# A change to a kernel

A Trainium2 kernel in raw Bass. Each change is traced through the code before it is run; then its result is given, and at the end why.

## The inputs

From the reference program:

~~~python
kernel_name = 'mk_gnn_preln_d2_gnn_r32_10fe89'
~~~

The reference program's inputs, by name, type and shape:

~~~text
x: float32 [50000, 128]
src: int32 [50000]
dst: int32 [50000]
edge_attr_64: float32 [50000, 64]
L0_gnn_Wq: float32 [128, 128]
L0_gnn_bq: float32 [128]
L0_gnn_Wk: float32 [128, 128]
L0_gnn_bk: float32 [128]
L0_gnn_Wv: float32 [128, 128]
L0_gnn_bv: float32 [128]
L0_gnn_Wskip: float32 [128, 128]
L0_gnn_bskip: float32 [128]
L1_gnn_W_kernel: float32 [128, 256]
L1_gnn_W_bias: float32 [256]
L1_gnn_We_kernel: float32 [64, 128]
L1_gnn_We_bias: float32 [128]
~~~

## The kernel

This version passes the check below. Parts that the changes do not touch are left out, as marked.

~~~python
from contextlib import ExitStack
import numpy as np
import concourse.bass as bass
from concourse import mybir
from concourse.alu_op_type import AluOpType as ALU
F32 = mybir.dt.float32
BF16 = mybir.dt.bfloat16
I32 = mybir.dt.int32
ACT = mybir.ActivationFunctionType
AX_X = mybir.AxisListType.X
N, D, E, HEADS, DE = 50000, 128, 50000, 4, 64
CH = D // HEADS
NODES = 100
TILES = N // NODES
WIN = 128
B = 10
BATCHES = TILES // B
PAIRS = B // 2
BH = B * HEADS
FIRST = PAIRS - 1
EPS = 1e-5
BIG = 3.0e38
SCALE = 1.0 / float(np.sqrt(CH))
ROWS = 125
EROWS = E // ROWS
TG = TILES // ROWS
RSQRT_BITS = float(0x5F3759DF)
NEWTON = 3
N_IDX, N_SEG, N_STAT, N_TILE, N_MID, N_FIN = 4, 3, 4 + 3 * NEWTON, 3 * PAIRS, 4, 4 * PAIRS
N_OUT = 3 * PAIRS
STAT_STEPS = N_STAT + 1
T_DVE = (STAT_STEPS + 8, STAT_STEPS + 6)
T_ACT = (3, 2)
T_PE = (2, 2)
C_DVE = (STAT_STEPS + 16, STAT_STEPS + 4)
C_ACT = (4, 2)
C_PE = (5, 2)
NEVER = 2.0 * TILES
class Batch:
    def __init__(self, off, i=None):
        self.off, self.i = off, i
    def plus(self, n):
        return Batch(self.off + n, self.i)
# ... lines 44 to 49 left out
    def count(self, per, n):
        return self.off * per + n if self.known else self.i * (2 * per) + (self.off * per + n)
    def half(self, per, n):
        return (self.off // 2) * per + n if self.known else self.i * per + ((self.off // 2) * per + n)
def wait(eng, sem, value):
    if isinstance(value, int) and value <= 0:
        return
    eng.wait_ge(sem, value)
def pairs_ahead(k, j):
    return k.plus(j // PAIRS), j % PAIRS
def exists(k):
    return not k.known or 0 <= k.off < BATCHES
def steps(eng, body, first, last):
    inner = first + 3
    rounds = (last - 2 - inner) // 2
    for n in range(first, inner):
        body(Batch(n))
    with eng.Fori(0, rounds) as i:
        for n in (inner, inner + 1):
            body(Batch(n, i))
    for n in range(inner + 2 * rounds, last + 1):
        body(Batch(n))
def build(nc, x, edges, ea, Wq, bq, Wk, bk, Wv, bv, Ws, bs, W1, b1, We, be, out):
    x1 = nc.dram_tensor("x1_rows", (N, D), F32, kind="Internal").ap()
    starts_dram = nc.dram_tensor("window_starts", (2 * TG, ROWS), I32, kind="Internal").ap()
    with ExitStack() as ctx:
        def sb(name, shape, dt=F32):
            return ctx.enter_context(nc.sbuf_tensor("sb_" + name, shape, dt))
        def bank(name):
            return ctx.enter_context(nc.psum_tensor("ps_" + name, [128, 512], F32))
        def sem(name):
            return ctx.enter_context(nc.semaphore(name))
# ... lines 82 to 87 left out
        w0 = sb("w0", [128, 4, D])
# ... lines 89 to 100 left out
        cmp1 = sb("cmp1", [ROWS, TG, EROWS])
# ... lines 102 to 115 left out
        unsorted = sb("unsorted", [1, 3])
        tile_no = sb("tile_no", [1, TILES])
        zeros = sb("zeros", [1, TILES])
        run_len = sb("run_len", [1, TILES])
        is_long = sb("is_long", [1, TILES])
        later = sb("later", [1, TILES])
        later_min = sb("later_min", [1, TILES])
        chunk_lo = sb("chunk_lo", [1, TILES])
        chunk_hi = sb("chunk_hi", [1, TILES])
        long_count_f = sb("long_count_f", [1, 1])
# ... lines 126 to 162 left out
        shift = sb("shift", [128, 2, 2 * B])
        hn = sb("hn", [NODES, 2, 2, D])
        hs = sb("hs", [128, 2, 2, D])
        hT = sb("hT", [128, 2, 2, 2, 128])
        qkv = sb("qkv", [128, 2, B, 3 * D])
        prod = sb("prod", [128, 2, D])
        alpha = sb("alpha", [128, 2, 128])
# ... lines 170 to 183 left out
        ps_hT, ps_qkv = banks[0:2], banks[2:4]
# ... lines 185 to 200 left out
        list_step = sem("list_step")
# ... lines 202 to 258 left out
        L0, L1 = Layer(0), Layer(1)
# ... lines 260 to 288 left out
        def _(sp):
# ... lines 290 to 316 left out
            def windows(k):
                p = k.par
                wait(sp, L0.idx, k.plus(-2).count(N_IDX, 2))
                sp.wait_ge(starts_in, 16)
                for t in range(B):
                    start = sp.value_load(starts[0:1, bass.ds(k.count(B, t), 1)], min_val=0, max_val=E - WIN)
                    sp.dma_start(rows_i[t:t + 1, p, :],
                                 edges[bass.ds(start, WIN), :].rearrange("(o e) two -> o (e two)", o=1)
                                 ).then_inc(L0.win[p], 16)
            def features(k):
                p = k.par
                wait(sp, L1.agg, k.plus(-2).count(B, B))
                sp.wait_ge(starts_in, 16)
                for t in range(B):
                    start = sp.value_load(starts[0:1, bass.ds(k.count(B, t), 1)], min_val=0, max_val=E - WIN)
                    sp.dma_start(eaw[:, p, t, 0:DE], ea[bass.ds(start, WIN), :]).then_inc(L1.ea[p], 16)
            def nodes(L, k, table, part):
                p = k.par
                first, last = ((0, 2 * FIRST), (2 * FIRST, B))[part]
                wait(sp, L.tile, k.plus(-2).count(N_TILE, 3 * last // 2))
                rows = table[bass.ds(k.count(B * NODES, first * NODES), (last - first) * NODES), :]
                sp.dma_start(xn[:, p, first:last, :], rows.rearrange("(t n) d -> n t d", n=NODES)
                             ).then_inc(L.xn[part][p], 16)
# ... lines 340 to 344 left out
            def step(L, table, to, done, per, k):
                if exists(k.plus(1)):
                    nodes(L, k.plus(1), table, 1)
                    if L is L1:
                        features(k.plus(1))
                if L is L0 and exists(k.plus(3)):
                    windows(k.plus(3))
                if exists(k.plus(2)):
                    nodes(L, k.plus(2), table, 0)
                if exists(k.plus(-1)):
                    store(L, k.plus(-1), to, done, per)
            windows(Batch(0))
            for part in (0, 1):
                nodes(L0, Batch(0), x, part)
            nodes(L0, Batch(1), x, 0)
            windows(Batch(1))
            windows(Batch(2))
            steps(sp, lambda k: step(L0, x, x1, L0.fin, N_FIN, k), 0, BATCHES)
            def long_rows(L, S, table):
                def before(i, tile, n):
                    sp.wait_ge(S.dve_tile, i * T_DVE[S.n])
                    sp.sem_inc(S.go, 1)
                    sp.dma_start(xn[:, 0, 0, :], table[bass.ds(tile * NODES, NODES), :]).then_inc(S.rows, 16)
                return before
# ... lines 369 to 445 left out
        def _(dve):
# ... lines 447 to 499 left out
            dve.wait_ge(bias_step, 3)
            dve.tensor_tensor(bres[:, 1, :], bres[:, 0, :], bpart[:, 1, :], ALU.subtract).then_inc(bias_step, 1)
            dve.wait_ge(bias_step, 4)
            dve.tensor_copy(bpart[:, 2, :], bres[:, 1, :]).then_inc(bias_step, 1)
# ... lines 504 to 506 left out
            def list_long_tiles():
                lo = starts[0:1, TILES:2 * TILES]
                hi = starts[0:1, TILES + 1:2 * TILES + 1]
                dve.wait_ge(starts_in, 16)
                dve.tensor_tensor(run_len[:], hi, starts[0:1, 0:TILES], ALU.subtract)
                dve.tensor_scalar(chunk_lo[:], lo, 1.0 / ROWS, -1.0, ALU.mult, ALU.add)
                dve.tensor_scalar(chunk_hi[:], hi, 1.0 / ROWS, 2.0, ALU.mult, ALU.add)
                dve.wait_ge(falls_summed, 1)
                dve.tensor_scalar(unsorted[:, 0:1], ps_mT[0:1, 0:1], 1.0, None, ALU.min).then_inc(list_step, 1)
                dve.wait_ge(list_step, 4)
                dve.tensor_scalar(unsorted[:, 1:2], unsorted[:, 0:1], -1.0, 1.0, ALU.mult, ALU.add)
                dve.tensor_scalar(unsorted[:, 2:3], unsorted[:, 0:1], float(EROWS), None, ALU.mult)
                dve.tensor_scalar(is_long[:], run_len[:], float(WIN), unsorted[:, 0:1], ALU.is_gt, ALU.max
                                  ).then_inc(list_step, 1)
                dve.wait_ge(list_step, 5)
                dve.tensor_scalar(first_chunk[:], chunk_lo[:], 0.0, unsorted[:, 1:2], ALU.max, ALU.mult)
                dve.tensor_scalar(end_chunk[:], chunk_hi[:], unsorted[:, 2:3], float(EROWS), ALU.max, ALU.min
                                  ).then_inc(list_step, 1)
                dve.tensor_reduce(long_count_f[:], is_long[:], AX_X, ALU.add).then_inc(list_step, 1)
                dve.tensor_scalar(later[:], is_long[:], -NEVER, NEVER, ALU.mult, ALU.add).then_inc(list_step, 1)
                dve.wait_ge(list_step, 8)
                dve.tensor_copy(long_count[:], long_count_f[:]).then_inc(list_step, 1)
                dve.tensor_tensor(later[:], later[:], tile_no[:], ALU.add).then_inc(list_step, 1)
                dve.wait_ge(list_step, 10)
                dve.tensor_tensor_scan(later_min[:, ::-1], zeros[:, ::-1], later[:, ::-1], 2 * NEVER,
                                       ALU.add, ALU.min).then_inc(list_step, 1)
                dve.wait_ge(list_step, 11)
                dve.tensor_scalar(next_long[:], later_min[:], float(TILES - 1), None, ALU.min).then_inc(list_step, 1)
            def idx_rows(k):
                p = k.par
                dve.wait_ge(L0.win[p], k.half(16 * B, 16 * B))
                wait(dve, L0.turned_idx, k.plus(-2).count(1, 1))
                wait(dve, L0.spread, k.plus(-2).count(1, 1))
                pairs = rows_i[:, p, :].rearrange("b (e two) -> b e two", two=2)
                dve.tensor_copy(rows_f[:, p, 0, :], pairs[:, :, 0]).then_inc(L0.idx, 1)
                dve.tensor_scalar(rows_f[:, p, 1, :], pairs[:, :, 1], n0tab[:, bass.ds(k.count(1, 0), 1)], None,
                                  ALU.subtract).then_inc(L0.idx, 1)
            def idx_cols(k):
                dve.wait_ge(L0.turned_idx, k.count(1, 1))
                cols = bass.ds(k.count(B, 0), B)
                dve.tensor_copy(src_all[:, cols], ps_misc[:, 0:B]).then_inc(L0.idx, 1)
                dve.tensor_copy(drel_all[:, cols], ps_misc[:, B:2 * B]).then_inc(L0.idx, 1)
            def gather_cols(L, k):
                dve.wait_ge(L0.idx, k.count(N_IDX, 3))
                wait(dve, L.gat[k.par], k.half(16 * B, 0))
                dve.tensor_scalar(src_idx[:, k.par, :], src_all[:, bass.ds(k.count(B, 0), B)], 0, None, ALU.add
                                  ).then_inc(L.cols, 1)
            def segment_mask(k):
                p = k.par
                dve.wait_ge(L0.spread, k.count(1, 1))
                wait(dve, L0.seg, k.plus(-1).count(N_SEG, N_SEG))
                dve.tensor_copy(drep[:], ps_misc[0:BH, 0:WIN]).then_inc(L0.seg, 1)
                dve.wait_ge(L0.seg, k.count(N_SEG, 1))
                dve.tensor_tensor(dne[:], drep[:, 1:WIN], drep[:, 0:WIN - 1], ALU.not_equal).then_inc(L0.seg, 1)
                dve.wait_ge(L0.seg, k.count(N_SEG, 2))
                dve.tensor_scalar(segm[:, p, 1:WIN], dne[:], -BIG, None, ALU.mult).then_inc(L0.seg, 1)
            def members(L, k, first, last, used):
                p, tiles = k.par, last - first
                dve.wait_ge(L0.idx, k.count(N_IDX, 4))
                wait(dve, L.agg, used)
                dve.tensor_tensor(member[:, p, first:last, :],
                                  drel_all[:, bass.ds(k.count(B, first), tiles)].unsqueeze(2)
                                  .to_broadcast([128, tiles, NODES]),
                                  iota[:].unsqueeze(1).to_broadcast([128, tiles, NODES]), ALU.is_equal
                                  ).then_inc(L.member, 1)
            def source_stats(L, k):
                p = k.par
                dve.wait_ge(L.gat[p], k.half(16 * B, 16 * B))
                wait(dve, L.stat, k.plus(-2).count(N_STAT, 1))
                for t in range(B):
                    ins = dve.bn_stats(st[:, p, B + t, :], xs[:, p, t, :])
                ins.then_inc(L.bn, 1)
            def node_stats(L, k, part):
                p = k.par
                first, last = ((0, 2 * FIRST), (2 * FIRST, B))[part]
                dve.wait_ge(L.xn[part][p], k.half(16, 16))
                if part == 0:
                    wait(dve, L.stat, k.plus(-2).count(N_STAT, 1))
                for t in range(first, last):
                    ins = dve.bn_stats(st[0:NODES, p, t, :], xn[:, p, t, :])
                if part == 1:
                    ins.then_inc(L.bn, 1)
# ... lines 589 to 612 left out
            def stat_step(L, k, n):
                if n == 0:
                    dve.wait_ge(L.bn, k.count(2, 2))
                    wait(dve, L.shift, k.plus(-1).count(1, 1))
                else:
                    dve.wait_ge(L.stat, k.count(N_STAT, n))
                if n == N_STAT - 1:
                    wait(dve, L.relu, k.plus(-2).count(2 * B, 2 * B))
                stat_math(n, k.par, slice(0, 2 * B)).then_inc(L.shift if n == N_STAT else L.stat, 1)
            def all_stats(L, k):
                source_stats(L, k)
                node_stats(L, k, 0)
                node_stats(L, k, 1)
                for n in range(N_STAT + 1):
                    stat_step(L, k, n)
# ... lines 628 to 636 left out
            def below_max(k):
                p = k.par
                dve.wait_ge(L0.maxT, k.count(1, 1))
                wait(dve, L0.exp, k.plus(-1).count(1, 1))
                dve.tensor_tensor(dl[:], alpha[:, p, 0:BH], ps_misc[:, 0:BH], ALU.subtract).then_inc(L0.mid, 1)
            def weigh(k):
                p = k.par
                dve.wait_ge(L0.exp, k.count(1, 1))
                wait(dve, L0.agg, k.plus(-2).count(PAIRS, PAIRS))
                split = dict(h=HEADS)
                dve.tensor_tensor(vw[:, p, :, 0:D].rearrange("e t (h c) -> e t h c", **split),
                                  qkv[:, p, :, 2 * D:3 * D].rearrange("e t (h c) -> e t h c", **split),
                                  vw[:, p, :, D:D + HEADS].unsqueeze(3).to_broadcast([128, B, HEADS, CH]),
                                  ALU.mult).then_inc(L0.mid, 1)
            def pair_scores(k, j):
                p = k.par
                dve.wait_ge(L0.dv, k.count(PAIRS, j + 1))
                dve.wait_ge(L0.qkv_sb, k.count(B, 2 * j + 2))
                wait(dve, L0.tile, k.count(N_TILE, 3 * j))
                t2 = slice(2 * j, 2 * j + 2)
                dve.tensor_tensor(prod[:], ps_dv[:, 2 * D:4 * D].rearrange("e (t c) -> e t c", t=2),
                                  qkv[:, p, t2, D:2 * D], ALU.mult).then_inc(L0.tile, 1)
                if j == 0:
                    wait(dve, L0.fin, k.plus(-2).count(N_FIN, N_FIN))
                dve.tensor_tensor(xsk[:, p, t2, :], xn[:, p, t2, :],
                                  ps_dv[0:NODES, 0:2 * D].rearrange("e (t c) -> e t c", t=2), ALU.add
                                  ).then_inc(L0.tile, 1)
                dve.wait_ge(L0.tile, k.count(N_TILE, 3 * j + 1))
                if j == 0:
                    wait(dve, L0.mid, k.plus(-2).count(N_MID, 3))
                dve.tensor_reduce(alpha[:, p, 2 * HEADS * j:2 * HEADS * (j + 1)],
                                  prod[:].rearrange("e t (h c) -> e (t h) c", h=HEADS), AX_X, ALU.add
                                  ).then_inc(L0.tile, 1)
            def out_step(k, j, n):
                p = k.par
                t2 = slice(2 * j, 2 * j + 2)
                a = ps_pair[j % 2][0:NODES, 0:2 * (D + 4)].rearrange("n (t c) -> n t c", t=2)
                if n == 0:
                    dve.wait_ge(L0.agg, k.count(PAIRS, j + 1))
                wait(dve, L0.fin, k.count(N_FIN, 4 * j + n))
                if n == 0:
                    dve.tensor_scalar(den[:], a[:, :, D:D + HEADS], 1e-16, None, ALU.add).then_inc(L0.fin, 1)
                elif n == 1:
                    dve.reciprocal(rden[:], den[:]).then_inc(L0.fin, 1)
                elif n == 2:
                    dve.tensor_tensor(att[:].rearrange("n t (h c) -> n t h c", h=HEADS),
                                      a[:, :, 0:D].rearrange("n t (h c) -> n t h c", h=HEADS),
                                      rden[:].unsqueeze(3).to_broadcast([NODES, 2, HEADS, CH]), ALU.mult
                                      ).then_inc(L0.fin, 1)
                else:
                    if j == 0:
                        wait(dve, L0.stored[p], k.half(16, 0))
                        dve.wait_ge(L0.tile, k.count(N_TILE, N_TILE))
                    dve.tensor_tensor(xo[:, p, t2, :], att[:], xsk[:, p, t2, :], ALU.add).then_inc(L0.fin, 1)
            def step0(k):
                this, prev, nxt, nxt2 = (exists(k.plus(n)) for n in (0, -1, 1, 2))
                def out_and_stats(j, first):
                    for n in range(4):
                        if prev:
                            out_step(k.plus(-1), j, n)
                        if nxt and first is not None and first + n <= N_STAT:
                            stat_step(L0, k.plus(1), first + n)
                if this:
                    segment_mask(k)
                if nxt2:
                    idx_rows(k.plus(2))
                if prev:
                    pair_scores(k.plus(-1), PAIRS - 1)
                if nxt2:
                    idx_cols(k.plus(2))
                    gather_cols(L0, k.plus(2))
                if nxt:
                    node_stats(L0, k.plus(1), 0)
                if prev:
                    segment_max(k.plus(-1))
                if nxt:
                    node_stats(L0, k.plus(1), 1)
                    stat_step(L0, k.plus(1), 0)
                if this:
                    pair_scores(k, 0)
                if nxt:
                    stat_step(L0, k.plus(1), 1)
                if prev:
                    below_max(k.plus(-1))
                if nxt:
                    for n in (2, 3):
                        stat_step(L0, k.plus(1), n)
                if prev:
                    weigh(k.plus(-1))
                if nxt:
                    stat_step(L0, k.plus(1), 4)
                if this:
                    pair_scores(k, 1)
                out_and_stats(0, 5)
                for n in range(9, STAT_STEPS):
                    if nxt:
                        stat_step(L0, k.plus(1), n)
                    if this and n == 10:
                        pair_scores(k, 2)
                out_and_stats(1, None)
                out_and_stats(2, None)
                if this:
                    pair_scores(k, 3)
                if nxt:
                    members(L0, k.plus(1), 0, 6, k.plus(-1).count(PAIRS, 3))
                out_and_stats(3, None)
                out_and_stats(4, None)
                if nxt:
                    members(L0, k.plus(1), 6, B, k.plus(-1).count(PAIRS, PAIRS))
                if nxt2:
                    source_stats(L0, k.plus(2))
            for n in range(2):
                idx_rows(Batch(n))
                idx_cols(Batch(n))
                gather_cols(L0, Batch(n))
            list_long_tiles()
            members(L0, Batch(0), 0, 6, 0)
            members(L0, Batch(0), 6, B, 0)
            all_stats(L0, Batch(0))
            source_stats(L0, Batch(1))
            steps(dve, step0, 0, BATCHES)
            def sum_step(k, j, n):
                p, q = k.par, (k.par * PAIRS + j) % 2
                t2 = slice(2 * j, 2 * j + 2)
                a = ps_self[q][0:NODES, 0:2 * D].rearrange("n (t c) -> n t c", t=2)
                m = ps_msg[q][0:NODES, 0:2 * (D + 4)].rearrange("n (t c) -> n t c", t=2)
                if n == 0:
                    dve.wait_ge(L1.qkv, k.count(B, 2 * j + 2))
                    wait(dve, L1.tile, k.count(N_OUT, 3 * j))
                    dve.tensor_tensor(yself[:], xn[:, p, t2, :], a, ALU.add).then_inc(L1.tile, 1)
                elif n == 1:
                    dve.tensor_scalar(deg[:], m[:, :, D:D + 1], 1.0, None, ALU.max).then_inc(L1.tile, 1)
                else:
                    dve.wait_ge(L1.tile, k.count(N_OUT, 3 * j + 2))
                    if j == 0:
                        wait(dve, L1.stored[p], k.half(16, 0))
                    for t in range(2):
                        ins = dve.scalar_tensor_tensor(xo[:, p, 2 * j + t, :], m[:, t, 0:D], deg[:, t, :],
                                                       yself[:, t, :], ALU.mult, ALU.add)
                    ins.then_inc(L1.tile, 1)
# ... lines 777 to 805 left out
                def before(i, tile, n):
                    base = i * T_DVE[S.n]
                    dve.wait_ge(S.rows, i * 16)
                    dve.bn_stats(st[0:NODES, 0, 0, :], xn[:, 0, 0, :]).then_inc(S.dve_tile, 1)
                    for m in range(STAT_STEPS):
                        dve.wait_ge(S.dve_tile, base + (1 + m))
                        stat_math(m, 0, slice(0, 1)).then_inc(S.dve_tile, 1)
                    dve.memset(acc[:], 0.0).then_inc(S.dve_tile, 1)
                    dve.memset(run_max[:], -BIG).then_inc(S.dve_tile, 1)
                    dve.wait_ge(S.pe_tile, i * T_PE[S.n] + 2)
                    if S is S0:
                        ins = dve.tensor_tensor(xsk[:, 0, 0, :], xn[:, 0, 0, :], ps_dv[0:NODES, 0:D], ALU.add)
                    else:
                        ins = dve.tensor_tensor(yself[:, 0, :], xn[:, 0, 0, :], ps_self[0][0:NODES, 0:D], ALU.add)
                    ins.then_inc(S.dve_tile, 1)
# ... lines 821 to 913 left out
        def _(act):
            def relu_pair(L, k, j, freed_sem, freed):
                p, q = k.par, (k.par * PAIRS + j) % 2
                if j == 0:
                    act.wait_ge(L.shift, k.count(1, 1))
                wait(act, freed_sem, freed)
                for t in range(2):
                    n = 2 * j + t
                    nc.scalar.activation(hn[:, q, t, :], xn[:, p, n, :], ACT.Relu,
                                         scale=rstd[0:NODES, p, n:n + 1], bias=shift[0:NODES, p, n:n + 1]
                                         ).then_inc(L.relu, 1)
                    nc.scalar.activation(hs[:, q, t, :], xs[:, p, n, :], ACT.Relu,
                                         scale=rstd[:, p, B + n:B + n + 1], bias=shift[:, p, B + n:B + n + 1]
                                         ).then_inc(L.relu, 1)
            def copy_hT(k, j):
                q = (k.par * PAIRS + j) % 2
                act.wait_ge(L0.hT, k.count(PAIRS, j + 1))
                wait(act, L0.dv, k.count(PAIRS, j - 1))
                src = ps_hT[q][:, :].rearrange("c (t s n) -> c t s n", t=2, s=2)
                nc.scalar.copy(hT[:, q, :, 0, 0:NODES], src[:, :, 0, 0:NODES])
                nc.scalar.copy(hT[:, q, :, 1, :], src[:, :, 1, :]).then_inc(L0.hT_sb, 1)
            def copy_qkv(k, j):
                p = k.par
                for t in range(2 * j, 2 * j + 2):
                    act.wait_ge(L0.qkv, k.count(B, t + 1))
                    if t == 0:
                        wait(act, L0.mid, k.plus(-2).count(N_MID, 4))
                    nc.scalar.copy(qkv[:, p, t, :], ps_qkv[t % 2][:, 0:3 * D]).then_inc(L0.qkv_sb, 1)
            def copy_memberT(k, g):
                t, n = 4 * g, min(4, B - 4 * g)
                act.wait_ge(L0.mT, k.count(3, g + 1))
                if g == 0:
                    wait(act, L0.dv, k.plus(-2).count(PAIRS, PAIRS))
                nc.scalar.copy(memberT[:, k.par, t:t + n, :],
                               ps_mT[0:NODES, 0:n * WIN].rearrange("n (t e) -> n t e", e=WIN)).then_inc(L0.mT_sb, 1)
            def exps(k):
                p = k.par
                act.wait_ge(L0.mid, k.count(N_MID, 3))
                wait(act, L0.agg, k.plus(-2).count(PAIRS, PAIRS))
                nc.scalar.activation(vw[:, p, :, D:D + HEADS], dl[:].rearrange("e (t h) -> e t h", h=HEADS),
                                     ACT.Exp, scale=SCALE).then_inc(L0.exp, 1)
            def step0(k):
                this, prev = exists(k), exists(k.plus(-1))
                for j in range(PAIRS):
                    ahead, a = pairs_ahead(k, j + 2)
                    if exists(ahead) and (this or a >= 2):
                        relu_pair(L0, ahead, a, L0.hT, ahead.count(PAIRS, a - 1))
                    ahead, a = pairs_ahead(k, j + 1)
                    if exists(ahead) and (this or a >= 1):
                        copy_hT(ahead, a)
                    if this and j == 0:
                        copy_memberT(k, 1)
                    if this:
                        copy_qkv(k, j)
                    if this and j == 0:
                        copy_memberT(k, 2)
                    if prev and j == 1:
                        exps(k.plus(-1))
                if exists(k.plus(1)):
                    copy_memberT(k.plus(1), 0)
# ... lines 974 to 995 left out
                def before(i, tile, n):
                    act.wait_ge(S.dve_tile, i * T_DVE[S.n] + (1 + STAT_STEPS))
                    nc.scalar.activation(hn[:, 0, 0, :], xn[:, 0, 0, :], ACT.Relu, scale=rstd[0:NODES, 0, 0:1],
                                         bias=shift[0:NODES, 0, 0:1]).then_inc(S.act_tile, 1)
                    act.wait_ge(S.pe_tile, i * T_PE[S.n] + 1)
                    nc.scalar.copy(hT[:, 0, 0, 0, 0:NODES], ps_hT[0][:, 0:NODES]).then_inc(S.act_tile, 1)
                    if S is S0:
                        act.wait_ge(S.pe_tile, i * T_PE[0] + 2)
                        nc.scalar.copy(qkv[0:NODES, 0, 0, 0:D], ps_qkv[0][0:NODES, 0:D]).then_inc(S.act_tile, 1)
# ... lines 1005 to 1034 left out
        def _(pe):
# ... lines 1036 to 1040 left out
            nc.tensor.transpose(ps_misc[0:2 * TG, 0:ROWS], st_f[:], ident[0:ROWS, 0:ROWS]).then_inc(starts_turned, 1)
            pe.wait_ge(list_step, 3)
            nc.tensor.matmul(ps_mT[0:1, 0:1], falls_any[:], ones[0:ROWS, 0:1], start=True, stop=True
                             ).then_inc(falls_summed, 1)
# ... lines 1045 to 1049 left out
            def turn_idx(k):
                p = k.par
                pe.wait_ge(L0.idx, k.count(N_IDX, 2))
                wait(pe, L0.idx, k.plus(-1).count(N_IDX, N_IDX))
                wait(pe, L0.seg, k.plus(-2).count(N_SEG, 1))
                wait(pe, L0.mid, k.plus(-4).count(N_MID, 3))
                pe.sem_inc(L0.small_turn, 1)
                nc.tensor.transpose(ps_misc[:, 0:B], rows_f[:, p, 0, :], ident[0:B, 0:B])
                nc.tensor.transpose(ps_misc[:, B:2 * B], rows_f[:, p, 1, :], ident[0:B, 0:B]
                                    ).then_inc(L0.turned_idx, 1)
            def spread_rows(k):
                wait(pe, L0.fin, k.plus(-2).count(N_FIN, 4 * 3 + 3))
                wait(pe, L0.mid, k.plus(-2).count(N_MID, 3))
                pe.wait_ge(L0.idx, k.plus(1).count(N_IDX, N_IDX) if exists(k.plus(1)) else
                           k.count(N_IDX, N_IDX))
                nc.tensor.matmul(ps_misc[0:BH, 0:WIN], rep[:], rows_f[:, k.par, 1, :], start=True, stop=True
                                 ).then_inc(L0.spread, 1)
            def turn_members(k, g):
                p, t = k.par, 4 * g
                if g < 2:
                    pe.wait_ge(L0.member, k.count(2, g + 1))
                wait(pe, L0.mT_sb, k.count(3, g))
                for n in range(min(4, B - t)):
                    last = nc.tensor.transpose(ps_mT[0:NODES, n * WIN:(n + 1) * WIN], member[:, p, t + n, :], ident[:])
                last.then_inc(L0.mT, 1)
            def turn_h(k, j):
                q = (k.par * PAIRS + j) % 2
                pe.wait_ge(L0.relu, k.count(2 * B, 4 * j + 4))
                wait(pe, L0.hT_sb, k.count(PAIRS, j - 1))
                out4 = ps_hT[q][:, :].rearrange("c (t s n) -> c t s n", t=2, s=2)
                for t in range(2):
                    nc.tensor.transpose(out4[:, t, 0, 0:NODES], hn[:, q, t, :], ident[0:NODES, 0:NODES])
                    last = nc.tensor.transpose(out4[:, t, 1, :], hs[:, q, t, :], ident[:])
                last.then_inc(L0.hT, 1)
            def project(k, j):
                q = (k.par * PAIRS + j) % 2
                pe.wait_ge(L0.hT_sb, k.count(PAIRS, j + 1))
                for t in range(2):
                    n = 2 * j + t
                    wait(pe, L0.qkv_sb, k.count(B, n - 1))
                    nc.tensor.matmul(ps_qkv[n % 2][:, 0:D], hT[:, q, t, 0, :], w0[:, 0, :], start=True, stop=False)
                    nc.tensor.matmul(ps_qkv[n % 2][:, 0:D], ones_b[:], bsplit[:, 0:D], start=False, stop=True)
                    kv = ps_qkv[n % 2][:, D:3 * D]
                    nc.tensor.matmul(kv, hT[:, q, t, 1, :], w0[:, 1:3, :].rearrange("c j n -> c (j n)"),
                                     start=True, stop=False)
                    nc.tensor.matmul(kv, ones_b[:], bsplit[:, D:3 * D], start=False, stop=True
                                     ).then_inc(L0.qkv, 1)
            def skip_and_qe(k, j):
                p, q = k.par, (k.par * PAIRS + j) % 2
                pe.wait_ge(L0.qkv_sb, k.count(B, 2 * j + 2))
                if j == 0:
                    pe.wait_ge(L0.mT_sb, k.count(3, 3))
                    wait(pe, L0.tile, k.plus(-1).count(N_TILE, N_TILE))
                else:
                    pe.wait_ge(L0.tile, k.count(N_TILE, 3 * j - 1))
                for t in range(2):
                    sk = ps_dv[:, t * D:(t + 1) * D]
                    nc.tensor.matmul(sk, hT[:, q, t, 0, :], w0[:, 3, :], start=True, stop=False)
                    nc.tensor.matmul(sk, ones_b[:], bsplit[:, 3 * D:4 * D], start=False, stop=True)
                for t in range(2):
                    last = nc.tensor.matmul(ps_dv[:, (2 + t) * D:(3 + t) * D], memberT[:, p, 2 * j + t, :],
                                            qkv[0:NODES, p, 2 * j + t, 0:D], start=True, stop=True)
                last.then_inc(L0.dv, 1)
            def turn_alpha(k):
                if not exists(k.plus(1)):
                    wait(pe, L0.fin, k.plus(-1).count(N_FIN, 4 * 3 + 3))
                pe.wait_ge(L0.tile, k.count(N_TILE, N_TILE))
                pe.wait_ge(L0.seg, k.plus(1).count(N_SEG, 1) if exists(k.plus(1)) else
                           k.count(N_SEG, 1))
                if exists(k.plus(3)):
                    pe.wait_ge(L0.idx, k.plus(3).count(N_IDX, N_IDX))
                nc.tensor.transpose(ps_misc[:, 0:WIN], alpha[:, k.par, :], ident[:]).then_inc(L0.aT, 1)
            def turn_max(k):
                pe.wait_ge(L0.mid, k.count(N_MID, 2))
                pe.sem_inc(L0.small_turn, 1)
                nc.tensor.transpose(ps_misc[:, 0:BH], smax[:], ident[0:BH, 0:BH]).then_inc(L0.maxT, 1)
            def aggregate(k, j):
                p = k.par
                pe.wait_ge(L0.mid, k.count(N_MID, 4))
                wait(pe, L0.fin, k.count(N_FIN, 4 * j - 5 if j > 1 else -1))
                for t in range(2):
                    last = nc.tensor.matmul(ps_pair[j % 2][0:NODES, t * (D + 4):(t + 1) * (D + 4)],
                                            member[:, p, 2 * j + t, :], vw[:, p, 2 * j + t, :],
                                            start=True, stop=True)
                last.then_inc(L0.agg, 1)
            def step0(k):
                this, prev = exists(k), exists(k.plus(-1))
                if this:
                    spread_rows(k)
                for j in range(PAIRS):
                    behind, a = pairs_ahead(k, j - 1)
                    if exists(behind) and (this or j == 0):
                        skip_and_qe(behind, a)
                    if this and j == 0 and exists(k.plus(2)):
                        turn_idx(k.plus(2))
                    ahead, a = pairs_ahead(k, j + 1)
                    if this and exists(ahead):
                        turn_h(ahead, a)
                    if this and j == 0:
                        turn_members(k, 1)
                    if this:
                        project(k, j)
                    if this and j == 0:
                        turn_members(k, 2)
                    if prev:
                        if j == 0:
                            turn_alpha(k.plus(-1))
                        if j == 1:
                            turn_max(k.plus(-1))
                        for n in ((), (), (0,), (1, 2), (3, 4))[j]:
                            aggregate(k.plus(-1), n)
                if exists(k.plus(1)):
                    turn_members(k.plus(1), 0)
            for n in range(2):
                turn_idx(Batch(n))
            turn_h(Batch(0), 0)
            turn_members(Batch(0), 0)
            steps(pe, step0, 0, BATCHES)
            def turn_and_sum(k, t):
                p, q = k.par, (k.par * PAIRS + t // 2) % 2
                pe.wait_ge(L1.relu, k.count(2 * B, 2 * t + 2))
                if t == 0:
                    pe.wait_ge(L1.member, k.count(1, 1))
                    pe.wait_ge(L1.ea[p], k.half(16 * B, 16 * B))
                wait(pe, L1.hT_sb, k.count(B, t - 1))
                ps = ps_t1[t % 2]
                nc.tensor.transpose(ps[:, 0:NODES], hn[:, q, t % 2, :], ident[0:NODES, 0:NODES])
# ... lines 1177 to 1198 left out
                def before(i, tile, n):
                    pe.wait_ge(S.act_tile, i * T_ACT[S.n] + 1)
                    nc.tensor.transpose(ps_hT[0][:, 0:NODES], hn[:, 0, 0, :], ident[0:NODES, 0:NODES]
                                        ).then_inc(S.pe_tile, 1)
                    pe.wait_ge(S.act_tile, i * T_ACT[S.n] + 2)
                    rows = hT[:, 0, 0, 0, 0:NODES]
                    if S is S0:
                        targets = ((ps_qkv[0], w0[:, 0, :], 0), (ps_dv, w0[:, 3, :], 3 * D))
                    else:
                        targets = ((ps_self[0], w1[:, 0:D], 4 * D),)
                    for to, w, b in targets:
                        nc.tensor.matmul(to[0:NODES, 0:D], rows, w, start=True, stop=False)
                        last = nc.tensor.matmul(to[0:NODES, 0:D], ones_b[:, 0:NODES], bsplit[:, b:b + D],
                                                start=False, stop=True)
                    last.then_inc(S.pe_tile, 1)
# ... lines 1214 to 1255 left out
_ORDER = ["x", "edges", "edge_attr_64", "L0_gnn_Wq", "L0_gnn_bq", "L0_gnn_Wk", "L0_gnn_bk", "L0_gnn_Wv", "L0_gnn_bv",
          "L0_gnn_Wskip", "L0_gnn_bskip", "L1_gnn_W_kernel", "L1_gnn_W_bias", "L1_gnn_We_kernel", "L1_gnn_We_bias"]
def kernel(**inputs):
# ... lines 1259 to 1264 left out
    args = [nc.dram_tensor(n, a.shape, mybir.dt.from_np(a.dtype), kind="ExternalInput").ap() for n, a in ins.items()]
    out = nc.dram_tensor("out_rows", (N, D), F32, kind="ExternalOutput").ap()
# ... lines 1267 to 1270 left out
~~~

## The check

Each version is built for the chip and then run in the instruction-level simulator with its race detector on. The run must end, and the outputs must be finite and agree with the reference within bounds. A version can fail by a data race, a semaphore race, a deadlock, NaN or inf, wrong values, a read of memory that it has not written, or a refusal by the build. The simulator fills memory that was never written with NaN and refuses most reads of bytes that still belong to an earlier tile. The race detector takes semaphore waits and drains, with what follows from them, as order. Queue order serves between TensorE's matmuls and transposes, except in the row-tile case below; on another engine it does not order a compute instruction's write after an earlier compute instruction's read, whatever the distance. It also counts as data races, when nothing orders them, two engines on one PSUM bank and 32-partition quadrant, reads included; two matmuls from different row tiles of one tiling mode into one bank and quadrant; and two Pool instructions in which different Q7 cores both read or both write the same 16 partitions, the cores being counted from each operand's start partition. A wait on an engine's compute instruction covers its earlier compute instructions. Most reads of SBUF or PSUM bytes last written under another tensor's name are refused, padding included.

## Change 1, to the kernel above

~~~diff
--- before.py
+++ after.py
@@ -61,7 +61,7 @@
     return not k.known or 0 <= k.off < BATCHES
 def steps(eng, body, first, last):
     inner = first + 3
-    rounds = (last - 2 - inner) // 2
+    rounds = (last - 4 - inner) // 2
     for n in range(first, inner):
         body(Batch(n))
     with eng.Fori(0, rounds) as i:
@@ -116,9 +116,8 @@
         unsorted = sb("unsorted", [1, 3])
         tile_no = sb("tile_no", [1, TILES])
         zeros = sb("zeros", [1, TILES])
-        run_len = sb("run_len", [1, TILES])
-        is_long = sb("is_long", [1, TILES])
-        later = sb("later", [1, TILES])
+        cmp1_row = cmp1[0:1, :, :].rearrange("o g r -> o (g r)")
+        run_len, is_long, later = (cmp1_row[:, n * TILES:(n + 1) * TILES] for n in range(3))
         later_min = sb("later_min", [1, TILES])
         chunk_lo = sb("chunk_lo", [1, TILES])
         chunk_hi = sb("chunk_hi", [1, TILES])
@@ -163,7 +162,7 @@
         shift = sb("shift", [128, 2, 2 * B])
         hn = sb("hn", [NODES, 2, 2, D])
         hs = sb("hs", [128, 2, 2, D])
-        hT = sb("hT", [128, 2, 2, 2, 128])
+        hT = sb("hT", [128, PAIRS, 2, 2, 128])
         qkv = sb("qkv", [128, 2, B, 3 * D])
         prod = sb("prod", [128, 2, D])
         alpha = sb("alpha", [128, 2, 128])
@@ -347,8 +346,8 @@
                     nodes(L, k.plus(1), table, 1)
                     if L is L1:
                         features(k.plus(1))
-                if L is L0 and exists(k.plus(3)):
-                    windows(k.plus(3))
+                if L is L0 and exists(k.plus(4)):
+                    windows(k.plus(4))
                 if exists(k.plus(2)):
                     nodes(L, k.plus(2), table, 0)
                 if exists(k.plus(-1)):
@@ -356,9 +355,10 @@
             windows(Batch(0))
             for part in (0, 1):
                 nodes(L0, Batch(0), x, part)
+            windows(Batch(1))
             nodes(L0, Batch(1), x, 0)
-            windows(Batch(1))
             windows(Batch(2))
+            windows(Batch(3))
             steps(sp, lambda k: step(L0, x, x1, L0.fin, N_FIN, k), 0, BATCHES)
             def long_rows(L, S, table):
                 def before(i, tile, n):
@@ -508,7 +508,7 @@
                 lo = starts[0:1, TILES:2 * TILES]
                 hi = starts[0:1, TILES + 1:2 * TILES + 1]
                 dve.wait_ge(starts_in, 16)
-                dve.tensor_tensor(run_len[:], hi, starts[0:1, 0:TILES], ALU.subtract)
+                dve.tensor_tensor(run_len, hi, starts[0:1, 0:TILES], ALU.subtract)
                 dve.tensor_scalar(chunk_lo[:], lo, 1.0 / ROWS, -1.0, ALU.mult, ALU.add)
                 dve.tensor_scalar(chunk_hi[:], hi, 1.0 / ROWS, 2.0, ALU.mult, ALU.add)
                 dve.wait_ge(falls_summed, 1)
@@ -516,17 +516,17 @@
                 dve.wait_ge(list_step, 4)
                 dve.tensor_scalar(unsorted[:, 1:2], unsorted[:, 0:1], -1.0, 1.0, ALU.mult, ALU.add)
                 dve.tensor_scalar(unsorted[:, 2:3], unsorted[:, 0:1], float(EROWS), None, ALU.mult)
-                dve.tensor_scalar(is_long[:], run_len[:], float(WIN), unsorted[:, 0:1], ALU.is_gt, ALU.max
+                dve.tensor_scalar(is_long, run_len, float(WIN), unsorted[:, 0:1], ALU.is_gt, ALU.max
                                   ).then_inc(list_step, 1)
                 dve.wait_ge(list_step, 5)
                 dve.tensor_scalar(first_chunk[:], chunk_lo[:], 0.0, unsorted[:, 1:2], ALU.max, ALU.mult)
                 dve.tensor_scalar(end_chunk[:], chunk_hi[:], unsorted[:, 2:3], float(EROWS), ALU.max, ALU.min
                                   ).then_inc(list_step, 1)
-                dve.tensor_reduce(long_count_f[:], is_long[:], AX_X, ALU.add).then_inc(list_step, 1)
-                dve.tensor_scalar(later[:], is_long[:], -NEVER, NEVER, ALU.mult, ALU.add).then_inc(list_step, 1)
+                dve.tensor_reduce(long_count_f[:], is_long, AX_X, ALU.add).then_inc(list_step, 1)
+                dve.tensor_scalar(later, is_long, -NEVER, NEVER, ALU.mult, ALU.add).then_inc(list_step, 1)
                 dve.wait_ge(list_step, 8)
                 dve.tensor_copy(long_count[:], long_count_f[:]).then_inc(list_step, 1)
-                dve.tensor_tensor(later[:], later[:], tile_no[:], ALU.add).then_inc(list_step, 1)
+                dve.tensor_tensor(later, later, tile_no[:], ALU.add).then_inc(list_step, 1)
                 dve.wait_ge(list_step, 10)
                 dve.tensor_tensor_scan(later_min[:, ::-1], zeros[:, ::-1], later[:, ::-1], 2 * NEVER,
                                        ALU.add, ALU.min).then_inc(list_step, 1)
@@ -689,22 +689,15 @@
                         dve.wait_ge(L0.tile, k.count(N_TILE, N_TILE))
                     dve.tensor_tensor(xo[:, p, t2, :], att[:], xsk[:, p, t2, :], ALU.add).then_inc(L0.fin, 1)
             def step0(k):
-                this, prev, nxt, nxt2 = (exists(k.plus(n)) for n in (0, -1, 1, 2))
+                this, prev, nxt, nxt2, nxt3 = (exists(k.plus(n)) for n in (0, -1, 1, 2, 3))
                 def out_and_stats(j, first):
                     for n in range(4):
                         if prev:
                             out_step(k.plus(-1), j, n)
                         if nxt and first is not None and first + n <= N_STAT:
                             stat_step(L0, k.plus(1), first + n)
-                if this:
-                    segment_mask(k)
-                if nxt2:
-                    idx_rows(k.plus(2))
                 if prev:
                     pair_scores(k.plus(-1), PAIRS - 1)
-                if nxt2:
-                    idx_cols(k.plus(2))
-                    gather_cols(L0, k.plus(2))
                 if nxt:
                     node_stats(L0, k.plus(1), 0)
                 if prev:
@@ -715,31 +708,37 @@
                 if this:
                     pair_scores(k, 0)
                 if nxt:
-                    stat_step(L0, k.plus(1), 1)
+                    for n in (1, 2, 3):
+                        stat_step(L0, k.plus(1), n)
                 if prev:
                     below_max(k.plus(-1))
                 if nxt:
-                    for n in (2, 3):
+                    for n in (4, 5, 6, 7):
                         stat_step(L0, k.plus(1), n)
                 if prev:
                     weigh(k.plus(-1))
                 if nxt:
-                    stat_step(L0, k.plus(1), 4)
+                    for n in (8, 9):
+                        stat_step(L0, k.plus(1), n)
                 if this:
                     pair_scores(k, 1)
-                out_and_stats(0, 5)
-                for n in range(9, STAT_STEPS):
-                    if nxt:
-                        stat_step(L0, k.plus(1), n)
-                    if this and n == 10:
-                        pair_scores(k, 2)
+                out_and_stats(0, 10)
+                if nxt:
+                    segment_mask(k.plus(1))
+                if nxt3:
+                    idx_rows(k.plus(3))
+                if nxt3:
+                    idx_cols(k.plus(3))
+                    gather_cols(L0, k.plus(3))
                 out_and_stats(1, None)
+                if this:
+                    pair_scores(k, 2)
                 out_and_stats(2, None)
-                if this:
-                    pair_scores(k, 3)
                 if nxt:
                     members(L0, k.plus(1), 0, 6, k.plus(-1).count(PAIRS, 3))
                 out_and_stats(3, None)
+                if this:
+                    pair_scores(k, 3)
                 out_and_stats(4, None)
                 if nxt:
                     members(L0, k.plus(1), 6, B, k.plus(-1).count(PAIRS, PAIRS))
@@ -749,10 +748,14 @@
                 idx_rows(Batch(n))
                 idx_cols(Batch(n))
                 gather_cols(L0, Batch(n))
+            segment_mask(Batch(0))
+            idx_rows(Batch(2))
+            idx_cols(Batch(2))
             list_long_tiles()
             members(L0, Batch(0), 0, 6, 0)
             members(L0, Batch(0), 6, B, 0)
             all_stats(L0, Batch(0))
+            gather_cols(L0, Batch(2))
             source_stats(L0, Batch(1))
             steps(dve, step0, 0, BATCHES)
             def sum_step(k, j, n):
@@ -928,10 +931,10 @@
             def copy_hT(k, j):
                 q = (k.par * PAIRS + j) % 2
                 act.wait_ge(L0.hT, k.count(PAIRS, j + 1))
-                wait(act, L0.dv, k.count(PAIRS, j - 1))
+                wait(act, L0.dv, k.plus(-1).count(PAIRS, j + 1))
                 src = ps_hT[q][:, :].rearrange("c (t s n) -> c t s n", t=2, s=2)
-                nc.scalar.copy(hT[:, q, :, 0, 0:NODES], src[:, :, 0, 0:NODES])
-                nc.scalar.copy(hT[:, q, :, 1, :], src[:, :, 1, :]).then_inc(L0.hT_sb, 1)
+                nc.scalar.copy(hT[:, j, :, 0, 0:NODES], src[:, :, 0, 0:NODES])
+                nc.scalar.copy(hT[:, j, :, 1, :], src[:, :, 1, :]).then_inc(L0.hT_sb, 1)
             def copy_qkv(k, j):
                 p = k.par
                 for t in range(2 * j, 2 * j + 2):
@@ -955,14 +958,14 @@
             def step0(k):
                 this, prev = exists(k), exists(k.plus(-1))
                 for j in range(PAIRS):
-                    ahead, a = pairs_ahead(k, j + 2)
-                    if exists(ahead) and (this or a >= 2):
-                        relu_pair(L0, ahead, a, L0.hT, ahead.count(PAIRS, a - 1))
                     ahead, a = pairs_ahead(k, j + 1)
                     if exists(ahead) and (this or a >= 1):
                         copy_hT(ahead, a)
                     if this and j == 0:
                         copy_memberT(k, 1)
+                    ahead, a = pairs_ahead(k, j + 2)
+                    if exists(ahead) and (this or a >= 2):
+                        relu_pair(L0, ahead, a, L0.hT, ahead.count(PAIRS, a - 1))
                     if this:
                         copy_qkv(k, j)
                     if this and j == 0:
@@ -1050,18 +1053,17 @@
             def turn_idx(k):
                 p = k.par
                 pe.wait_ge(L0.idx, k.count(N_IDX, 2))
-                wait(pe, L0.idx, k.plus(-1).count(N_IDX, N_IDX))
+                if k.known and k.off < 3:
+                    wait(pe, L0.idx, k.plus(-1).count(N_IDX, N_IDX))
                 wait(pe, L0.seg, k.plus(-2).count(N_SEG, 1))
-                wait(pe, L0.mid, k.plus(-4).count(N_MID, 3))
                 pe.sem_inc(L0.small_turn, 1)
                 nc.tensor.transpose(ps_misc[:, 0:B], rows_f[:, p, 0, :], ident[0:B, 0:B])
                 nc.tensor.transpose(ps_misc[:, B:2 * B], rows_f[:, p, 1, :], ident[0:B, 0:B]
                                     ).then_inc(L0.turned_idx, 1)
             def spread_rows(k):
-                wait(pe, L0.fin, k.plus(-2).count(N_FIN, 4 * 3 + 3))
                 wait(pe, L0.mid, k.plus(-2).count(N_MID, 3))
-                pe.wait_ge(L0.idx, k.plus(1).count(N_IDX, N_IDX) if exists(k.plus(1)) else
-                           k.count(N_IDX, N_IDX))
+                if k.known and k.off < 2:
+                    pe.wait_ge(L0.idx, k.plus(1).count(N_IDX, N_IDX))
                 nc.tensor.matmul(ps_misc[0:BH, 0:WIN], rep[:], rows_f[:, k.par, 1, :], start=True, stop=True
                                  ).then_inc(L0.spread, 1)
             def turn_members(k, g):
@@ -1082,20 +1084,19 @@
                     last = nc.tensor.transpose(out4[:, t, 1, :], hs[:, q, t, :], ident[:])
                 last.then_inc(L0.hT, 1)
             def project(k, j):
-                q = (k.par * PAIRS + j) % 2
                 pe.wait_ge(L0.hT_sb, k.count(PAIRS, j + 1))
                 for t in range(2):
                     n = 2 * j + t
                     wait(pe, L0.qkv_sb, k.count(B, n - 1))
-                    nc.tensor.matmul(ps_qkv[n % 2][:, 0:D], hT[:, q, t, 0, :], w0[:, 0, :], start=True, stop=False)
+                    nc.tensor.matmul(ps_qkv[n % 2][:, 0:D], hT[:, j, t, 0, :], w0[:, 0, :], start=True, stop=False)
                     nc.tensor.matmul(ps_qkv[n % 2][:, 0:D], ones_b[:], bsplit[:, 0:D], start=False, stop=True)
                     kv = ps_qkv[n % 2][:, D:3 * D]
-                    nc.tensor.matmul(kv, hT[:, q, t, 1, :], w0[:, 1:3, :].rearrange("c j n -> c (j n)"),
+                    nc.tensor.matmul(kv, hT[:, j, t, 1, :], w0[:, 1:3, :].rearrange("c j n -> c (j n)"),
                                      start=True, stop=False)
                     nc.tensor.matmul(kv, ones_b[:], bsplit[:, D:3 * D], start=False, stop=True
                                      ).then_inc(L0.qkv, 1)
             def skip_and_qe(k, j):
-                p, q = k.par, (k.par * PAIRS + j) % 2
+                p = k.par
                 pe.wait_ge(L0.qkv_sb, k.count(B, 2 * j + 2))
                 if j == 0:
                     pe.wait_ge(L0.mT_sb, k.count(3, 3))
@@ -1104,20 +1105,19 @@
                     pe.wait_ge(L0.tile, k.count(N_TILE, 3 * j - 1))
                 for t in range(2):
                     sk = ps_dv[:, t * D:(t + 1) * D]
-                    nc.tensor.matmul(sk, hT[:, q, t, 0, :], w0[:, 3, :], start=True, stop=False)
+                    nc.tensor.matmul(sk, hT[:, j, t, 0, :], w0[:, 3, :], start=True, stop=False)
                     nc.tensor.matmul(sk, ones_b[:], bsplit[:, 3 * D:4 * D], start=False, stop=True)
                 for t in range(2):
                     last = nc.tensor.matmul(ps_dv[:, (2 + t) * D:(3 + t) * D], memberT[:, p, 2 * j + t, :],
                                             qkv[0:NODES, p, 2 * j + t, 0:D], start=True, stop=True)
                 last.then_inc(L0.dv, 1)
             def turn_alpha(k):
+                wait(pe, L0.fin, k.plus(-1).count(N_FIN, 4 * 3 + 3))
+                pe.wait_ge(L0.tile, k.count(N_TILE, N_TILE))
+                if k.known and k.off == 0:
+                    pe.wait_ge(L0.idx, k.plus(3).count(N_IDX, N_IDX))
                 if not exists(k.plus(1)):
-                    wait(pe, L0.fin, k.plus(-1).count(N_FIN, 4 * 3 + 3))
-                pe.wait_ge(L0.tile, k.count(N_TILE, N_TILE))
-                pe.wait_ge(L0.seg, k.plus(1).count(N_SEG, 1) if exists(k.plus(1)) else
-                           k.count(N_SEG, 1))
-                if exists(k.plus(3)):
-                    pe.wait_ge(L0.idx, k.plus(3).count(N_IDX, N_IDX))
+                    wait(pe, L0.seg, k.count(N_SEG, 1))
                 nc.tensor.transpose(ps_misc[:, 0:WIN], alpha[:, k.par, :], ident[:]).then_inc(L0.aT, 1)
             def turn_max(k):
                 pe.wait_ge(L0.mid, k.count(N_MID, 2))
@@ -1126,6 +1126,10 @@
             def aggregate(k, j):
                 p = k.par
                 pe.wait_ge(L0.mid, k.count(N_MID, 4))
+                if j == 1 and exists(k.plus(4)):
+                    pe.wait_ge(L0.idx, k.plus(4).count(N_IDX, N_IDX))
+                elif j == 1 and exists(k.plus(2)):
+                    pe.wait_ge(L0.seg, k.plus(2).count(N_SEG, 1))
                 wait(pe, L0.fin, k.count(N_FIN, 4 * j - 5 if j > 1 else -1))
                 for t in range(2):
                     last = nc.tensor.matmul(ps_pair[j % 2][0:NODES, t * (D + 4):(t + 1) * (D + 4)],
@@ -1134,34 +1138,36 @@
                 last.then_inc(L0.agg, 1)
             def step0(k):
                 this, prev = exists(k), exists(k.plus(-1))
-                if this:
-                    spread_rows(k)
                 for j in range(PAIRS):
-                    behind, a = pairs_ahead(k, j - 1)
-                    if exists(behind) and (this or j == 0):
-                        skip_and_qe(behind, a)
-                    if this and j == 0 and exists(k.plus(2)):
-                        turn_idx(k.plus(2))
                     ahead, a = pairs_ahead(k, j + 1)
                     if this and exists(ahead):
                         turn_h(ahead, a)
                     if this and j == 0:
                         turn_members(k, 1)
+                    if prev:
+                        for n in ((), (), (0,), (1, 2), (3, 4))[j]:
+                            aggregate(k.plus(-1), n)
+                    behind, a = pairs_ahead(k, j - 1)
+                    if exists(behind) and (this or j == 0):
+                        skip_and_qe(behind, a)
+                    if j == 2 and exists(k.plus(1)):
+                        spread_rows(k.plus(1))
                     if this:
                         project(k, j)
                     if this and j == 0:
                         turn_members(k, 2)
-                    if prev:
-                        if j == 0:
-                            turn_alpha(k.plus(-1))
-                        if j == 1:
-                            turn_max(k.plus(-1))
-                        for n in ((), (), (0,), (1, 2), (3, 4))[j]:
-                            aggregate(k.plus(-1), n)
+                    if j == 2 and exists(k.plus(3)):
+                        turn_idx(k.plus(3))
+                    if prev and j == 0:
+                        turn_alpha(k.plus(-1))
+                    if prev and j == 1:
+                        turn_max(k.plus(-1))
                 if exists(k.plus(1)):
                     turn_members(k.plus(1), 0)
             for n in range(2):
                 turn_idx(Batch(n))
+            spread_rows(Batch(0))
+            turn_idx(Batch(2))
             turn_h(Batch(0), 0)
             turn_members(Batch(0), 0)
             steps(pe, step0, 0, BATCHES)
~~~

### Trace

1. Hunks in order.
- `rounds`: loop length in every `steps`.
- `run_len`, `is_long`, `later`: views of `cmp1` partition 0.
- `hT`: PAIRS slots instead of 2.
- SP: `windows` one batch earlier, plus `windows(Batch(3))` in the prologue.
- DVE `list_long_tiles`: uses the views.
- DVE `step0`: stats, `segment_mask(k+1)`, `idx_rows/idx_cols/gather_cols(k+3)` and `pair_scores` moved; prologue extended.
- ACT: `copy_hT` gets slot j and a `dv` wait on the previous batch; `relu_pair` moves after it.
- PE: waits of `turn_idx`, `spread_rows`, `turn_alpha` and `aggregate` on ps_misc changed; `hT` slot j; `step0` and prologue reordered.

2. Loop bounds. With last=50 and inner=3, `rounds` is (50-4-3)//2 = 21, so the loop does batches 3..44 and the tail 45..50. Inside the loop `exists` is always true. The farthest reach is `windows(k.plus(4))`, 44+4=48, below 50. Tail 45 reaches 49, and 46 is cut by `exists`. Nothing is skipped or doubled.

3. Views. `cmp1` is [125, 4, 400], or 1600 fp32 in partition 0; three views need 1500. All accesses carry the name `cmp1`. Could run_len overwrite `cmp1` while an earlier instruction reads it? Its original users are in left-out lines. The write follows `dve.wait_ge(starts_in, 16)` and also the `turned_idx` waits of `idx_cols(0)`. PE issues `turn_idx` after `pe.wait_ge(list_step, 3)`, so DVE work up to that third increment is covered. Within the list, is_long reads run_len after list_step 4, an increment by a later DVE instruction, which covers run_len. `later` is still read after list_step 8 and 10.

4. `hT` grows from 8 to 20 blocks of 128. If fp32, that is 4096 to 10240 B, +6144; three [1,500] buffers save 6000, so growth is 144 B. The total cannot be formed. `project` reads columns 100..127 of slot 0 rows, which `copy_hT` does not write; their initialisation is left out, so whether it covers slots 2..4 is not on the page.

5. WAR on `hT`. Slot j of batch k was last read by `project(k-1,j)` and then `skip_and_qe(k-1,j)`. The latter increments dv to 5(k-1)+j+1, exactly `k.plus(-1).count(PAIRS, j + 1)`. For batch 0 this is ≤ 0 only where no previous batch exists (-4..0). Closed. The banks ps_hT and buffers hn/hs still alternate by q, with the `hT_sb` and `hT` waits unchanged.

6. What shares ps_misc? The old waits `L0.fin ... 4*3+3` before ps_misc writes suggest ps_pair[1] is the same bank; definition left out. Assume so. New PE order in step k: turn_alpha(k-1) at j0, turn_max(k-1) at j1, spread(k+1) then turn_idx(k+3) at j2, aggregate(k-1,1) at j3, aggregate(k-1,3) at j4.

7. ps_misc in a middle step, k=10.
- turn_alpha(9): waits fin(8) of 15, so out_step(8,3) n=2 has read the bank. Earlier idx_cols(12) was covered by aggregate(8,1).
- turn_max(9): mid 2.
- spread(11): waits mid(9) 3, below_max done.
- turn_idx(13): `seg` of batch 11, first count, so drep has been copied.
- aggregate(9,1): waits idx(13) all, so idx_cols(13) has read; the same DVE order puts segment_mask(11) before.
- aggregate(9,3): fin 7, out_step(9,1) n=2.
Each write follows a wait on its last reader.

8. First steps. Prologue: turn_idx(0); turn_idx(1) waits idx(0) all; spread(0) (`k.off < 2`) waits idx(1) all; turn_idx(2) waits seg(0) 1. Step 0: spread(1) waits idx(2) all; turn_idx(3) waits seg(1) 1. There are no aggregates in step 0, so turn_alpha(0) in step 1 waits idx(3) by `k.off == 0`. Step 1: spread(2) waits mid(0) 3. Closed.

9. Tail. Step 46: turn_idx(49), and aggregate(45,1) waits idx(49). Step 47: spread(48), and aggregate(46,1) takes the `elif` with seg(48). Step 48: spread(49), aggregate(47,1) takes seg(49). Steps 49 and 50 have neither spread nor turn_idx; turn_alpha(49) waits fin(48) 15. Closed.

10. `segm`: segment_mask(k+1) in step k writes the slot of batch k-1, which segment_max(k-1) (left out) uses earlier in the step. DVE queue order would not suffice. segment_mask waits spread(k+1), and PE issued that after mid(k-1) 3, an increment by below_max after segment_max. Ordered. rows_f: idx_rows(k+3) waits turned_idx and spread of k+1, both its readers.

11. Does DVE deadlock with PE? Step k. PE j0 skip(k-1,4) needs tile(k-1) 11, pair_scores(k-1,3), which is in DVE step k-1 after out(3); its own dv(k-1) 4 comes after aggregates (k-2,3),(k-2,4), needing fin 7 and 11, earlier in DVE. PE j2: aggregate(k-1,0) needs weigh, placed before pair_scores(k,1); skip(k,1) needs tile(k) 2 of pair_scores(k,0). DVE then does out(0) with agg 1. segment_mask(k+1) and idx_cols(k+3) need spread and turn_idx, behind project(k,2) only. PE j3 aggregate(1) needs idx(k+3), already next in DVE; skip(k,2) needs tile 5, done. pair_scores(k,2) comes after out(1), needing agg 2; skip(k,3) at j4 needs tile 8, and aggregate(4) needs fin 11 from out(2). No cycle.

12. ACT. At j0 copy_hT(k,1) needs turn_h(k,1), which needs relu pair 1 from the step before; for batch 0 it is in the left-out prologue, since the step begins with a=2 both before and after. copy_memberT(k,1) needs PE turn_members(k,1), right after turn_h. At j3 relu(k+1,0) needs shift(k+1), from `out_and_stats(0, 10)`: stats 0, 1-3, 4-7, 8-9, 10-13, all fourteen once. exps(k-1) at j1 needs below_max, which needs turn_max at PE j1. Closed.

13. SP and gathers. windows(k+4) waits idx(k+2) 2, from DVE step k-1. idx_rows(k+3) uses windows(k+3) issued in SP step k-1. A win[p] target cannot be filled early, since windows(k) needs idx_rows(k-2) done. gather_cols(2) waits gat[0] 160, and all_stats(0) has already required it. In step k, gather_cols(k+3) waits gathers of k+1, which source_stats(k+1) required a step before.

14. `small_turn` is still incremented before each small transpose, but in a new order; no wait on it is printed.

15. Every printed hazard found has a wait. The riskiest new access is turn_idx/spread into ps_misc just before aggregate(k-1,1) reuses that bank, closed by `pe.wait_ge(L0.idx, k.plus(4).count(N_IDX, N_IDX))`. Residual risk lies in the left-out hT initialisation, space and `small_turn`. The forecast is a pass.

Verdict before the run: it passes the check (chance of passing: 82 in 100).

### Result

The version passed the check.

## Why change 1 passed

A near version failed with a semaphore race:

~~~text
SemaphoreRace: The program ends on core 0 but no engine of the core is ordered after these semaphore increments. Wait for each on core 0 before the program ends (a plain Pool drain also waits for Pool's own DMAs):
  semaphore $117 L0_win_loaded0: SP (I-1369) (incremented it to 4016), SP (I-1389) (incremented it to 4032), SP (I-1409) (incremented it to 4048), 6 more, and last SP (I-1549) (incremented it to 4160)
~~~

From that version to this one:

~~~diff
--- before.py
+++ after.py
@@ -62,5 +62,5 @@
 def steps(eng, body, first, last):
     inner = first + 3
-    rounds = (last - 2 - inner) // 2
+    rounds = (last - 4 - inner) // 2
     for n in range(first, inner):
         body(Batch(n))
~~~

The easiest place to break is the look-ahead in the rolled loop. Inside `eng.Fori` a batch has an unknown number, and `exists` returns true for any such batch, so no guard cuts `windows(k.plus(4))`. Change 1 lengthens that reach from 3 to 4. With `rounds = (last - 4 - inner) // 2` there are 21 rounds, batches 3 to 44. The last call in the loop is `windows` of batch 48, and steps 45 to 50 are unrolled, where `exists` stops batch 50.

The near version keeps `last - 2`, giving 22 rounds, batches 3 to 46. Its last trip issues `windows` of batch 50, which does not exist. The message matches: the 25 real even batches, 0 to 48, raise `L0_win_loaded0` to 25 × 160 = 4000. The ten extra DMAs take it from 4016 to 4160. No `idx_rows` waits for them, so the program ends with increments that no engine is ordered after. The old kernel could use `last - 2` because its `windows(k.plus(3))` reached only batch 49 from batch 46.

The rule on unwaited increments comes from the message; the loop bound comes from the code. The rewritten ps_misc waits also hold, for instance `pe.wait_ge(L0.idx, k.plus(4).count(N_IDX, N_IDX))` before the aggregate of pair 1.

The trace in hindsight. The forecast was right. Step 2 decided it: 21 rounds, batches 3 to 44, reach 48, and `exists` cuts step 46. It did not work out that the old 22 rounds would have issued batch 50.

Step 11 is false in "spread and turn_idx, behind project(k,2) only": `spread_rows(k.plus(1))` is issued before `project(k,2)`, and both also follow aggregate(k-1,0) and skip_and_qe(k,1). The no-cycle finding stands.

Steps 3, 4, 6, 10, 12 and 14 rested partly on left-out lines: who makes the third `list_step` increment, the hT initialisation and space, the ps_pair and ps_misc bank, `segment_max`, the ACT prologue, and `small_turn`. The pass settles these for the simulator; none was run on a chip.

To carry over. When a change makes a software pipeline look further ahead, recompute the last trip of the rolled loop, where guards such as `exists` are always true, and check that the farthest batch it issues is real and is waited for.
